# A change to a kernel

A Trainium2 kernel in raw Bass. Each change is traced through the code before it is run; then its result is given, and at the end why.

## The inputs

The reference program's inputs, by name, type and shape:

~~~text
x: float32 [16, 256, 512]
ctx_2048: float32 [16, 256, 512]
L0_xattn_ssm_kernel: float32 [32, 512]
L0_xattn_D: float32 [32]
L0_ffn_router_w: float32 [16, 512]
L0_ffn_router_bias: float32 [16]
L0_ffn_Wu: float32 [16, 512, 256]
L0_ffn_Wg: float32 [16, 512, 256]
L0_ffn_Wd: float32 [16, 256, 512]
L0_ffn_Su: float32 [1, 512, 512]
L0_ffn_Sg: float32 [1, 512, 512]
L0_ffn_Sd: float32 [1, 512, 512]
~~~

## The kernel

This version passes the check below. Parts that the changes do not touch are left out, as marked.

~~~python
from contextlib import ExitStack, contextmanager
import concourse.bass as bass
from concourse import mybir
ALU = mybir.AluOpType
ACT = mybir.ActivationFunctionType
F32 = mybir.dt.float32
F32R = mybir.dt.float32r
U32 = mybir.dt.uint32
I32 = mybir.dt.int32
AX_X = mybir.AxisListType.X
P = 128
EPS = 1e-5
# ... lines 13 to 28 left out
class Shapes:
    def __init__(self, x, taps, router, wu):
        self.B, self.S, self.L = x.shape
        self.H = taps.shape[0]
        self.C = self.S // self.H
        self.T = self.B * self.S
        self.LC = self.L // P
        self.TT = self.T // P
        self.E = router.shape[0]
        self.F = wu.shape[2]
        self.HB = self.B // HALVES
        self.HT = self.HB * self.S // P
        self.CE = self.C + self.C // 2
        self.ND = self.C // 2 + 1
        self.NP = self.C * (self.C + 1) // 2
        self.R = 2 * P
# ... lines 45 to 47 left out
def prepare(nc, sh, taps, skip, router, taps_rev, router_T, ident, eps):
    H, L, LC, RB, E = sh.H, sh.L, sh.LC, sh.RB, sh.E
    with ExitStack() as ctx:
# ... lines 51 to 58 left out
        added = take("skip_added")
# ... lines 60 to 63 left out
        ps = ctx.enter_context(nc.psum_tensor("router_turned", [P, LC, E], F32))
        block = ctx.enter_context(nc.Block())
        @block.sync
        def _(sp):
# ... lines 68 to 70 left out
            sp.wait_ge(added, 1)
# ... lines 72 to 83 left out
            for c in range(LC):
                last = nc.tensor.transpose(ps[:, c, :], router_rows[:, c::LC], ident[0:E, 0:E])
            last.then_inc(router_turned, 1)
        @block.vector
        def _(dve):
            nc.vector.memset(eps[:, :], EPS)
            nc.vector.memset(rev[:, L:RB], 0.0).then_inc(cleared, 1)
            dve.wait_ge(loaded, 16)
            nc.vector.tensor_copy(rev[:, 0:L], raw[:, ::-1]).then_inc(turned, 1)
            dve.wait_ge(turned, 1)
            dve.wait_ge(cleared, 1)
            dve.wait_ge(d_loaded, 16)
            nc.vector.tensor_tensor(rev[:, L - 1:L], rev[:, L - 1:L], d[:, :], ALU.add).then_inc(added, 1)
            dve.wait_ge(router_turned, 1)
            nc.vector.tensor_copy(router_T[:, :, :], ps[:, :, :])
def change_rows(nc, sh, leaving, entering, x, ctx_rows, cT, qT, oT, x_mid, x_mid_normed, router_T, logits, ident, eps):
    L, LC, HB, H, C, CE, E = sh.L, sh.LC, sh.HB, sh.H, sh.C, sh.CE, sh.E
    U = 4
    NK = sh.S // P
    heads = P // C
    STEPS = sh.HT // U
    here = f"rows{leaving}{entering}"
    with ExitStack() as ctx:
        take = ctx.enter_context(phase_semaphores(nc))
        def sb(name, shape):
            return ctx.enter_context(nc.sbuf_tensor(f"{name}_{here}", shape, F32))
        def ps(name, shape=(P, L)):
            return ctx.enter_context(nc.psum_tensor(f"{name}_{here}", list(shape), F32))
        def sem(name):
            return take(f"{name}_{here}")
        def sems(name):
            return [sem(f"{name}{u}") for u in range(U)]
        if entering is not None:
            xin, cin, xn = sb("x_in", [P, U, L]), sb("c_in", [P, U, L]), sb("x_in_normed", [P, U, L])
            stats, mv, std, rstd = (sb("in_stats", [P, U, 6]), sb("in_mean_var", [P, U, 2]),
                                    sb("in_std", [P, U, 1]), sb("in_rstd", [P, U, 1]))
            psC, psX = [ps(f"turned_c{k}") for k in range(2)], [ps(f"turned_x{k}") for k in range(2)]
            x_loaded, c_loaded = sems("x_loaded"), sems("c_loaded")
            stats_done, mean_done, std_done, rstd_done = sem("stats"), sem("mean"), sem("std"), sem("rstd")
            x_normed, c_turned, x_turned = sem("x_normed"), sem("c_turned"), sem("x_turned")
            c_kept, x_kept = sem("c_kept"), sem("x_kept")
        if leaving is not None:
            l_x, l_mid, l_xn, packed = sb("x_out", [P, U, L]), sb("x_mid", [P, U, L]), sb("mid_normed", [P, U, L]), sb("packed", [P, 2, L])
            l_stats, l_mv, l_std, l_rstd = (sb("out_stats", [P, U, 6]), sb("out_mean_var", [P, U, 2]),
                                            sb("out_std", [P, U, 1]), sb("out_rstd", [P, U, 1]))
            xT = sb("mid_T", [P, 2, LC * P])
            psO = [ps(f"rows{k}") for k in range(2)]
            psT, psL = ps("mid_turned"), ps("logits", (P, U * E))
            l_loaded, mid_stored, normed_stored = sems("l_loaded"), sems("mid_stored"), sems("normed_stored")
            pack_done, o_turned, added = sem("pack"), sem("o_turned"), sem("added")
            l_stats_done, l_mean_done, l_std_done, l_rstd_done = sem("l_stats"), sem("l_mean"), sem("l_std"), sem("l_rstd")
            normed, l_turned = sem("normed"), sem("l_turned")
            xT_kept, logits_done, logits_kept = sem("xT_kept"), sem("logits"), sem("logits_kept")
        holds = sem("holds")
        block = ctx.enter_context(nc.Block())
        def rows(half, i, u):
            return bass.ds(i * (U * P) + (half * sh.HT + u) * P, P)
        def place(t, i, u):
            v = t[:, :].rearrange("p (c n) -> p c n", c=LC)
            v = v[:, :, bass.ds(i * (U // NK * H * CE) + (u // NK * H + u % NK * heads) * CE, heads * CE)]
            return v.rearrange("p c (h r) -> p c h r", r=CE)
        def keep(copy, t, src, i, u, done):
            d, s = place(t, i, u), src[:, :].rearrange("p (c h r) -> p c h r", c=LC, r=C)
            copy(d[:, :, :, 0:C], s)
# ... lines 148 to 312 stand in the diff
    GS = H * CE
    N = HB * NP
    ZR = gathered.shape[0] // (HALVES * (H // 2) * P)
    with ExitStack() as ctx:
        take = ctx.enter_context(phase_semaphores(nc))
        def sb(name, shape):
            return [ctx.enter_context(nc.sbuf_tensor(f"{name}{k}_conv{half}", shape, F32)) for k in range(2)]
        def sem(name):
            return take(f"{name}_conv{half}")
        traw, toep = sb("taps_rows", [P, L]), sb("toeplitz", [P, L])
        kv = sb("row_products", [P, G * NP])
        z = sb("terms", [P, G * C * C])
        y = [ctx.enter_context(nc.psum_tensor(f"conv_out{k}_{half}", [P, LC, 512], F32)) for k in range(2)]
        t_loaded = [sem(f"t_loaded{k}") for k in range(2)]
        prod_done = sem("prod_done")
        t_ready, conv_done, terms_done = sem("t_ready"), sem("conv_done"), sem("terms_done")
        folded, summed, holds = sem("folded"), sem("summed"), sem("holds")
        cleared, filled = sem("cleared"), sem("filled")
        ZERO_ROWS = gathered.shape[0] // (HALVES * (H // 2) * ZR)
        slots = gathered.rearrange("(n z) d -> n (z d)", z=ZR)
        zero = ctx.enter_context(nc.sbuf_tensor(f"zeros_conv{half}", [ZERO_ROWS, ZR * L], F32))
        block = ctx.enter_context(nc.Block())
        FULL = (ND - 1) * C
        def head(t, h, pattern, row=0, chunk=0):
            v = t[:, bass.ds(h * CE + (row + chunk * HB * GS), CE - row)]
            return bass.AP(tensor=v.tensor, offset=v.offset, ap=[list(v.ap[0])] + pattern)
        def terms(k):
            return z[k][:, :].rearrange("p (g t j) -> p g t j", t=C, j=C)
        @block.sync
        def _(sp):
            with sp.Fori(0, H // 2) as i:
                for k in range(2):
                    sp.wait_ge(t_ready, i * 2 + k + 1)
                    src = bass.AP(tensor=taps_rev.tensor, offset=taps_rev[bass.ds(i * 2 + k, 1), :].offset, ap=[[1, P], [1, L]])
                    sp.dma_start(traw[k][:, :], src).then_inc(t_loaded[k], 16)
        @block.gpsimd
        def _(pool):
            pool.sem_inc(folded, 2)
            def products(h, k):
                pool.wait_ge(conv_done, h + 1)
                each = kv[k][:, :].rearrange("p (g r) -> p g r", r=NP)
                nc.gpsimd.tensor_tensor(
                    each[:, :, 0:FULL].rearrange("p g (d j) -> p g d j", j=C),
                    head(cT, h, [[GS, G], [0, ND - 1], [1, C]]), head(cT, h, [[GS, G], [1, ND - 1], [1, C]]), ALU.mult)
                nc.gpsimd.tensor_tensor(each[:, :, FULL:NP], head(cT, h, [[GS, G], [1, C // 2]]),
                                        head(cT, h, [[GS, G], [1, C // 2]], C // 2), ALU.mult).then_inc(prod_done, 1)
            def fold(h, k):
                pool.wait_ge(terms_done, h + 3)
                nc.gpsimd.tensor_tensor(terms(k)[:, :, 0:C - ND, :], terms(k)[:, :, 0:C - ND, :],
                                        terms(k)[:, :, ND:C, :], ALU.add).then_inc(folded, 1)
            products(0, 0)
            products(1, 1)
            with pool.Fori(0, H // 2 - 1) as i:
                for k in range(2):
                    products(i * 2 + 2 + k, k)
                    fold(i * 2 + k, k)
            fold(H - 2, 0)
            fold(H - 1, 1)
        @block.scalar
        def _(act):
            act.sem_inc(t_ready, 2)
            act.wait_ge(cleared, 1)
            with act.Fori(0, H // 2) as i:
                for k in range(2):
# ... lines 377 to 379 left out
                act.dma_start(slots[bass.ds(i * ZERO_ROWS + half * (H // 2) * ZERO_ROWS, ZERO_ROWS), :],
# ... lines 381 to 383 left out
        def _(pe):
            pe.sem_inc(conv_done, 2)
            with pe.Fori(0, H // 2) as i:
# ... lines 387 to 397 left out
        def _(dve):
            dve.sem_inc(terms_done, 2)
            nc.vector.memset(zero[:, :], 0.0).then_inc(cleared, 1)
            dve.sem_inc(summed, 2)
            def multiply(h, k):
                dve.wait_ge(conv_done, h + 3)
                dve.wait_ge(summed, h + 1)
                zt = z[k][:, :].rearrange("p (c b t j) -> p c b t j", c=LC, b=HB, j=C)
                each = y[k][:, :, 0:N].rearrange("p c (b r) -> p c b r", r=NP)
                for c in range(LC):
                    q = head(qT, h, [[GS, HB], [1, ND - 1], [1, C]], 0, c)
                    nc.vector.tensor_tensor(zt[:, c, :, 0:ND - 1, :], each[:, c, :, 0:FULL].rearrange("p b (d j) -> p b d j", j=C), q, ALU.mult)
                for row, other in ((0, C // 2), (C // 2, 0)):
                    q = head(qT, h, [[HB * GS, LC], [GS, HB], [1, C // 2]], other)
                    nc.vector.tensor_tensor(zt[:, :, :, ND - 1, row:row + C // 2], each[:, :, :, FULL:NP], q, ALU.mult)
                for d in range(1, ND - 1):
                    for lo, hi, off in ((0, C - d, d), (C - d, C, d - C)):
                        q = head(qT, h, [[HB * GS, LC], [GS, HB], [1, hi - lo]], lo)
                        last = nc.vector.tensor_tensor(zt[:, :, :, ND - 1 + d, lo + off:hi + off], each[:, :, :, d * C + lo:d * C + hi], q, ALU.mult)
                last.then_inc(terms_done, 1)
            def add_up(h, k):
                dve.wait_ge(folded, h + 3)
                dve.sem_inc(holds, 1)
                nc.vector.tensor_reduce(head(qT, h, [[GS, G], [1, C]]),
                                        terms(k)[:, :, 0:ND, :].rearrange("p g t j -> p g j t"), AX_X, ALU.add).then_inc(summed, 1)
            multiply(0, 0)
            with dve.Fori(0, H // 2 - 1) as i:
# ... lines 425 to 431 left out
def routing(nc, sh, logits, bias, slots, weights, tile_expert, shared, s_hi, s_lo):
    E, TT, NT, R = sh.E, sh.TT, sh.NT, sh.R
    with ExitStack() as ctx:
        take = ctx.enter_context(phase_semaphores(nc))
        def sb(name, shape, dt=F32):
            return ctx.enter_context(nc.sbuf_tensor(f"{name}_route", shape, dt))
        def sem(name):
            return take(f"{name}_route")
        bias_b = sb("bias", [P, E])
# ... lines 441 to 448 left out
        ones, before = sb("ones", [P, P]), sb("before", [P, P])
# ... lines 450 to 454 left out
        KT = sh.T // R
# ... lines 456 to 464 left out
        psC = ctx.enter_context(nc.psum_tensor("counts_sum_route", [P, E * TT], F32))
# ... lines 466 to 471 left out
        lg = logits[:, :].rearrange("p (t e) -> p t e", e=E)
        @block.sync
        def _(sp):
            sp.dma_start(bias_b[:, :], bias.rearrange("(a e) -> a e", a=1).partition_broadcast(P).rearrange("p a e -> p (a e)")).then_inc(bias_loaded, 16)
# ... lines 476 to 478 left out
        def _(pool):
# ... lines 480 to 486 left out
            for n in range(len(shared)):
                pool.wait_ge(w_hi_done, n + 1)
                nc.gpsimd.tensor_tensor(s_lo[n][:, :, :], stage[n][:, :, :], f32(s_hi[n][:, :, :]), ALU.subtract)
# ... lines 490 to 497 left out
        def _(pe):
# ... lines 499 to 502 left out
            nc.tensor.matmul(psC[:, :], ones[:, :], flat, start=True, stop=True).then_inc(counted, 1)
        @block.vector
        def _(dve):
# ... lines 506 to 513 left out
            then(v.tensor_tensor(choice[:, :, :], lg, bias_b[:, :].unsqueeze(1).to_broadcast([P, TT, E]), ALU.add))
# ... lines 515 to 528 left out
            v.tensor_tensor(both[:, :, :], hot[:, 0, :, :], hot[:, 1, :, :], ALU.add).then_inc(both_done, 1)
            then(v.tensor_reduce(peak[:, :], lg, AX_X, ALU.max))
            v.tensor_tensor(shifted[:, :, :], lg, peak[:, :].unsqueeze(2).to_broadcast([P, TT, E]), ALU.subtract).then_inc(shift_done, 1)
            dve.wait_ge(exp_done, 1)
            then(v.tensor_reduce(total[:, :], expd[:, :, :], AX_X, ALU.add))
            then(v.reciprocal(inverse[:, :], total[:, :]))
            then(v.tensor_tensor(score[:, :, :], expd[:, :, :], inverse[:, :].unsqueeze(2).to_broadcast([P, TT, E]), ALU.mult))
            for k in range(2):
                last = v.tensor_tensor(picked[:, k, :, :], hot[:, k, :, :], score[:, :, :].rearrange("p t e -> p e t"), ALU.mult)
            then(last)
            for k in range(2):
                last = v.tensor_reduce(kept[:, k, :], picked[:, k, :, :].rearrange("p e t -> p t e"), AX_X, ALU.add)
            then(last)
            then(v.tensor_tensor(kept_sum[:, :], kept[:, 0, :], kept[:, 1, :], ALU.add))
            then(v.reciprocal(kept_inv[:, :], kept_sum[:, :]))
            then(v.tensor_tensor(weights[:, :, :], kept[:, :, :], kept_inv[:, :].unsqueeze(1).to_broadcast([P, 2, TT]), ALU.mult))
            dve.wait_ge(counted, 1)
            then(v.tensor_copy(counts[:, :, :], psC[:, :].rearrange("p (e t) -> p e t", t=TT)))
            then(v.tensor_tensor_scan(upto[:, :, :].rearrange("p e t -> p (e t)"), ones_row[:, :],
                                      counts[:, :, :].rearrange("p e t -> p (e t)"), 0.0, ALU.mult, ALU.add))
            then(v.tensor_tensor(rank[:, :, :], upto[:, :, :], counts[:, :, :], ALU.subtract))
            then(v.tensor_tensor(count[:, :], upto[:, :, TT - 1], rank[:, :, 0], ALU.subtract))
            then(v.tensor_scalar(full[:, :, :], step_at[:, 0:KT].unsqueeze(1).to_broadcast([P, E, KT]), float(R), None, ALU.mult))
            then(v.tensor_tensor(full[:, :, :], count[:, :].unsqueeze(2).to_broadcast([P, E, KT]), full[:, :, :], ALU.is_gt))
            then(v.tensor_reduce(tiles[:, :], full[:, :, :], AX_X, ALU.add))
            then(v.tensor_tensor_scan(tiles_upto[:, :], ones_row[:, 0:E], tiles[:, :], 0.0, ALU.mult, ALU.add))
            then(v.tensor_tensor(origin[:, :], tiles_upto[:, :], tiles[:, :], ALU.subtract))
            then(v.tensor_scalar(origin[:, :], origin[:, :], float(R), None, ALU.mult))
            then(v.tensor_tensor(origin[:, :], origin[:, :], rank[:, :, 0], ALU.subtract))
            then(v.tensor_tensor(rank[:, :, :], rank[:, :, :], psB[:, :].rearrange("p (e t) -> p e t", t=TT), ALU.add))
            then(v.tensor_tensor(rank[:, :, :], rank[:, :, :], origin[:, :].unsqueeze(2).to_broadcast([P, E, TT]), ALU.add))
            for k in range(2):
                last = v.tensor_tensor(picked[:, k, :, :], hot[:, k, :, :], rank[:, :, :], ALU.mult)
            then(last)
            for k in range(2):
                last = v.tensor_reduce(slot_f[:, k, :], picked[:, k, :, :].rearrange("p e t -> p t e"), AX_X, ALU.add)
# ... lines 565 to 568 left out
            then(v.tensor_reduce(owner_f[:, :], owner[:, :, :], AX_X, ALU.add))
            then(v.tensor_scalar(owner_f[:, :], owner_f[:, :], float(E - 1), None, ALU.min))
            then(v.tensor_copy(tile_expert[:, :], owner_f[0:1, :]))
def experts(nc, sh, gathered, results, tile_expert, wu, wg, wd, ident):
    L, LC, F, R, NT, E = sh.L, sh.LC, sh.F, sh.R, sh.NT, sh.E
    FC = F // P
    RT = R // P
    with ExitStack() as ctx:
        take = ctx.enter_context(phase_semaphores(nc))
        def pair(name, shape, dt=F32):
            return [ctx.enter_context(nc.sbuf_tensor(f"{name}{k}_expert", shape, dt)) for k in range(2)]
# ... lines 580 to 586 left out
        rows = pair("rows", [P, RT, L])
# ... lines 588 to 591 left out
        psT = ctx.enter_context(nc.psum_tensor("turned_expert", [P, LC, R], F32))
        psU = ctx.enter_context(nc.psum_tensor("up_expert", [P, FC * R], F32))
        psG = ctx.enter_context(nc.psum_tensor("gate_expert", [P, FC * R], F32))
# ... lines 595 to 607 left out
        def tiles(eng, first, last, body):
            with eng.Fori(0, (last - first) // 2) as i:
                for k in range(2):
                    body(i * 2 + (first + k), (first + k) % 2)
        @block.sync
        def _(sp):
            for k in range(2):
                sp.sem_inc(stored[k], 16)
            def load(j, s):
                sp.wait_ge(turned, j + 1)
                sp.dma_start(rows[s][:, :, :], gat[bass.ds(j, 1)].rearrange("j p r d -> (j p) r d")).then_inc(rows_loaded[s], 16)
                e = sp.value_load(tile_expert[0:1, bass.ds(j, 1)], min_val=0, max_val=E - 1)
                sp.wait_ge(up_lo_done, j + 1)
                for n, w in enumerate((wuv, wgv)):
                    sp.dma_start(up_raw[s][:, n, :, :].rearrange("p c n -> p (c n)"),
                                 w[bass.ds(e, 1)].rearrange("e p n -> (e p) n")).then_inc(up_loaded[s], 16)
                sp.wait_ge(dn_lo_done, j + 1)
                sp.dma_start(dn_raw[s][:, :, :].rearrange("p c n -> p (c n)"),
                             wdv[bass.ds(e, 1)].rearrange("e p n -> (e p) n")).then_inc(dn_loaded[s], 16)
            def store(j, s):
                sp.wait_ge(copied, j + 3)
                sp.dma_start(res[bass.ds(j, 1)].rearrange("j p r d -> (j p) r d"), out[s][:, :, :]).then_inc(stored[s], 16)
            load(0, 0)
            load(1, 1)
            load(2, 0)
            def body(j, s):
                load(j + 3, 1 - s)
                store(j, s)
            tiles(sp, 0, NT - 4, body)
            load(NT - 1, 1)
            for j in range(NT - 4, NT):
                store(j, j % 2)
# ... lines 640 to 642 left out
        def _(act):
            act.sem_inc(silu_done, 1)
            act.sem_inc(copied, 2)
            def split_up(j, s):
# ... lines 647 to 650 left out
                nc.scalar.activation(xhi[s][:, :, :], psT[:, :, :], ACT.Copy).then_inc(x_hi, 1)
# ... lines 652 to 660 left out
            def copy_out(j, s):
                act.wait_ge(down_done, j + 3)
                act.wait_ge(stored[s], (j - s) * 8 + 16)
                nc.scalar.copy(out[s][:, :, :], psY[s][:, :, :]).then_inc(copied, 1)
# ... lines 665 to 668 left out
            def body(j, s, ahead=True):
                if ahead:
                    split_up(j + 2, s)
                split_down(j + 1, 1 - s)
                hidden(j + 1, 1 - s)
                copy_out(j, s)
            tiles(act, 0, NT - 2, body)
            body(NT - 2, 0, False)
            copy_out(NT - 1, 1)
        @block.vector
        def _(dve):
            dve.sem_inc(h_done, 1)
            dve.sem_inc(up_lo_done, 2)
            dve.sem_inc(dn_lo_done, 2)
            dve.sem_inc(x_lo, 1)
            def split_up(j, s):
                dve.wait_ge(up_hi_done, j + 1)
                nc.vector.tensor_tensor(up_lo[s][:, :, :, :].rearrange("p n c f -> p (n c f)"),
                                        up_raw[s][:, :, :, :].rearrange("p n c f -> p (n c f)"),
                                        f32(up_hi[s][:, :, :, :].rearrange("p n c f -> p (n c f)")), ALU.subtract).then_inc(up_lo_done, 1)
                dve.wait_ge(x_hi, j + 1)
                nc.vector.tensor_tensor(xlo[s][:, :, :], psT[:, :, :], f32(xhi[s][:, :, :]), ALU.subtract).then_inc(x_lo, 1)
            def split_down(j, s):
                dve.wait_ge(dn_hi_done, j + 1)
                nc.vector.tensor_tensor(dn_lo[s][:, :, :], dn_raw[s][:, :, :], f32(dn_hi[s][:, :, :]), ALU.subtract).then_inc(dn_lo_done, 1)
            def hidden(j, s):
                dve.wait_ge(silu_done, j + 2)
                dve.wait_ge(gate_done, j + 1)
                nc.vector.tensor_tensor(h[s][:, :], psG[:, :], gate[s][:, :], ALU.mult).then_inc(h_done, 1)
# ... lines 698 to 701 left out
            def body(j, s, ahead=True):
                if ahead:
                    split_up(j + 2, s)
                split_down(j + 1, 1 - s)
                hidden(j + 1, 1 - s)
            tiles(dve, 0, NT - 2, body)
            body(NT - 2, 0, False)
        @block.gpsimd
        def _(pool):
            def body(j, s):
                pool.wait_ge(h_hi, j + 1)
                nc.gpsimd.tensor_tensor(hlo[s][:, :], h[s][:, :], f32(hhi[s][:, :]), ALU.subtract).then_inc(h_lo, 1)
            tiles(pool, 0, NT, body)
        @block.tensor
        def _(pe):
            pe.sem_inc(turned, 2)
            pe.sem_inc(down_done, 2)
            def turn(j, s):
                pe.wait_ge(rows_loaded[s], (j - s) * 8 + 16)
                pe.wait_ge(x_lo, j + 1)
                for r in range(RT):
                    for c in range(LC):
                        last = nc.tensor.transpose(psT[:, c, r * P:(r + 1) * P], rows[s][:, r, c::LC], ident[:, :])
                last.then_inc(turned, 1)
# ... lines 726 to 745 left out
            turn(0, 0)
            turn(1, 1)
            up(0, 0)
            def body(j, s, ahead=True):
                if ahead:
                    turn(j + 2, s)
                up(j + 1, 1 - s)
                down(j, s)
            tiles(pe, 0, NT - 2, body)
            body(NT - 2, 0, False)
            down(NT - 1, 1)
def shared_half(nc, sh, half, x_mid, x_normed, w_hi, w_lo, base, gathered, results, slots, weights, out, ident):
    L, LC, R = sh.L, sh.LC, sh.R
    FS = w_hi[0].shape[2]
    FC = FS // P
    RT = R // P
    NT = sh.T // 2 // R
    TH = sh.TT // 2
    last_half = half == 1
    with ExitStack() as ctx:
        take = ctx.enter_context(phase_semaphores(nc))
        def one(name, shape, dt=F32):
            return ctx.enter_context(nc.sbuf_tensor(f"{name}_sh{half}", shape, dt))
        def pair(name, shape, dt=F32):
            return [one(f"{name}{k}", shape, dt) for k in range(2)]
        def ps(name, shape):
            return ctx.enter_context(nc.psum_tensor(f"{name}_sh{half}", shape, F32))
# ... lines 773 to 776 left out
        rows = pair("rows", [P, RT, L])
# ... lines 778 to 780 left out
        xm, total = pair("x_mid", [P, RT, L]), pair("sum", [P, RT, L])
        psT, psU, psG = ps("turned", [P, LC, R]), ps("up", [P, FC * R]), ps("gate", [P, FC * R])
# ... lines 783 to 800 left out
        def tiles(eng, first, last, body):
            with eng.Fori(0, (last - first) // 2) as i:
                for k in range(2):
                    body(i * 2 + (first + k), (first + k) % 2)
        def rows_of(t, j, which=half):
            return t[bass.ds(j * R + which * NT * R, R), :].rearrange("(r p) d -> p r d", p=P)
        @block.sync
        def _(sp):
            for k in range(2):
                sp.sem_inc(stored[k], 16)
                if last_half:
                    sp.sem_inc(old_stored[k], 16)
            def load(j, s):
                sp.wait_ge(turned, j + 1)
                sp.dma_start(rows[s][:, :, :], rows_of(x_normed, j)).then_inc(rows_loaded[s], 16)
            def load_late(j, s):
                sp.wait_ge(summed, j + 1)
                sp.dma_start(xm[s][:, :, :], rows_of(x_mid, j)).then_inc(xm_loaded[s], 16)
# ... lines 819 to 821 left out
            def store(j, s):
                if last_half:
                    sp.wait_ge(old_finished, j + 1)
                    sp.dma_start(rows_of(out, j, 0), old_total[s][:, :, :]).then_inc(old_stored[s], 16)
                    sp.wait_ge(finished, j + 1)
                else:
                    sp.wait_ge(summed, j + 3)
                sp.dma_start(rows_of(out if last_half else base, j), total[s][:, :, :]).then_inc(stored[s], 16)
# ... lines 830 to 833 left out
            def body(j, s):
                load(j + 3, 1 - s)
                load_late(j + 1, 1 - s)
                store(j, s)
# ... lines 838 to 848 left out
        def _(pool):
            if not last_half:
                def fetch(t):
                    if t >= NB:
                        pool.wait_ge(sent[t % NB], 32 * (t // NB))
                    pool.dma_start(row[t % NB][:, :], x_normed[t * P:(t + 1) * P, :]).then_inc(row_loaded[t % NB], 16)
# ... lines 855 to 863 left out
                for k in range(NB):
                    pool.wait_ge(sent[k], 32 * (sh.TT // NB))
            else:
                for j in range(NT):
                    for y, loaded, read, t0 in ((old_res, old_loaded, old_finished, 0), (res, res_loaded, finished, TH)):
                        if j >= 2:
                            pool.wait_ge(read, j - 1)
                        for r in range(RT):
                            for k in range(2):
                                at = slots[:, k, t0 + j * RT + r:t0 + j * RT + r + 1]
                                pool.indirect_dma_start(out=y[j % 2][:, 2 * r + k, :], out_offset=None, in_=results,
                                                        in_offset=bass.IndirectOffsetOnAxis(ap=at, axis=0)).then_inc(loaded[j % 2], 16)
        @block.scalar
        def _(act):
            act.sem_inc(silu_done, 1)
            def high(j, s):
                act.wait_ge(turned, j + 3)
                nc.scalar.activation(xhi[s][:, :, :], psT[:, :, :], ACT.Copy).then_inc(x_hi, 1)
# ... lines 882 to 889 left out
            def body(j, s):
                high(j + 2, s)
                hidden(j + 1, 1 - s)
# ... lines 893 to 895 left out
        def _(dve):
            dve.sem_inc(h_done, 1)
            dve.sem_inc(x_lo, 1)
            dve.sem_inc(summed, 2)
            if last_half:
                dve.sem_inc(old_partial, 2)
            def low(j, s):
                dve.wait_ge(x_hi, j + 1)
                nc.vector.tensor_tensor(xlo[s][:, :, :], psT[:, :, :], f32(xhi[s][:, :, :]), ALU.subtract).then_inc(x_lo, 1)
            def hidden(j, s):
                dve.wait_ge(silu_done, j + 2)
                dve.wait_ge(gate_done, j + 1)
                nc.vector.tensor_tensor(h[s][:, :], psG[:, :], gate[s][:, :], ALU.mult).then_inc(h_done, 1)
                dve.wait_ge(h_hi, j + 1)
                nc.vector.tensor_tensor(hlo[s][:, :], h[s][:, :], f32(hhi[s][:, :]), ALU.subtract).then_inc(h_lo, 1)
# ... lines 911 to 922 left out
            def sums(j, s):
                dve.wait_ge(down_done, j + 1)
                dve.wait_ge(xm_loaded[s], (j - s) * 8 + 16)
                if last_half:
                    nc.vector.tensor_tensor(acc[:, :, :], psY[:, :, :], xm[s][:, :, :], ALU.add).then_inc(summed, 1)
# ... lines 928 to 933 left out
                else:
                    dve.wait_ge(stored[s], (j - s) * 8 + 16)
                    nc.vector.tensor_tensor(total[s][:, :, :], psY[:, :, :], xm[s][:, :, :], ALU.add).then_inc(summed, 1)
# ... lines 937 to 939 left out
            def body(j, s):
                low(j + 2, s)
                hidden(j + 1, 1 - s)
                if last_half:
                    old_rows(j, s)
                sums(j, s)
# ... lines 946 to 952 left out
        def _(pe):
            pe.sem_inc(turned, 2)
            def turn(j, s):
                pe.wait_ge(rows_loaded[s], (j - s) * 8 + 16)
                pe.wait_ge(x_lo, j + 1)
                for r in range(RT):
                    for c in range(LC):
                        last = nc.tensor.transpose(psT[:, c, r * P:(r + 1) * P], rows[s][:, r, c::LC], ident[:, :])
                last.then_inc(turned, 1)
# ... lines 962 to 983 left out
            def body(j, s):
                turn(j + 2, s)
                up(j + 1, 1 - s)
                down(j, s)
# ... lines 988 to 991 left out
def program(nc, x, context, taps, skip, router, bias, wu, wg, wd, su, sg, sd, out):
    sh = Shapes(x, taps, router, wu)
    rows, context_rows = x.rearrange("b s l -> (b s) l"), context.rearrange("b s l -> (b s) l")
# ... lines 995 to 998 left out
    x_mid, x_normed, base = dram("x_mid", (sh.T, sh.L)), dram("x_mid_normed", (sh.T, sh.L)), dram("base", (sh.T // 2, sh.L))
    gathered, results = dram("gathered", (sh.NT * sh.R, sh.L)), dram("results", (sh.NT * sh.R, sh.L))
    with ExitStack() as ctx:
        def sb(name, shape, dt=F32, scope=ctx):
            return scope.enter_context(nc.sbuf_tensor(name, shape, dt))
        ident, eps, router_T = sb("identity", [P, P]), sb("eps", [P, 1]), sb("router_T", [P, sh.LC, sh.E])
        logits = sb("logits", [P, sh.TT * sh.E])
        prepare(nc, sh, taps, skip, router, taps_rev, router_T, ident, eps)
        with ExitStack() as attention:
            cT, qT0, qT1 = (sb(name, [P, sh.LC * sh.HB * sh.H * sh.CE], F32, attention) for name in ("cT", "qT0", "qT1"))
# ... lines 1009 to 1037 left out
~~~

## The check

Each version is built for the chip and then run in the instruction-level simulator with its race detector on. The run must end, and the outputs must be finite and agree with the reference within bounds. A version can fail by a data race, a semaphore race, a deadlock, NaN or inf, wrong values, a read of memory that it has not written, or a refusal by the build. The simulator fills memory that was never written with NaN and refuses most reads of bytes that still belong to an earlier tile.

## Change 1, to the kernel above

~~~diff
--- before.py
+++ after.py
@@ -148,165 +148,190 @@
             copy(d[:, :, :, C:CE], s[:, :, :, 0:CE - C]).then_inc(done, 1)
         @block.sync
         def _(sp):
-            def load(i):
+            def body(a, b):
+                if a is not None:
+                    for u in range(U):
+                        if leaving is not None:
+                            sp.wait_ge(added, a * U + u + 1)
+                            sp.dma_start(l_x[:, u, :], x[rows(leaving, a, u), :]).then_inc(l_loaded[u], 16)
+                    for u in range(U):
+                        if entering is not None:
+                            sp.wait_ge(c_turned, a * U + u + 1)
+                            sp.dma_start(cin[:, u, :], ctx_rows[rows(entering, a, u), :]).then_inc(c_loaded[u], 16)
                 for u in range(U):
-                    n = i * U + u
-                    if leaving is not None:
-                        sp.wait_ge(added, n + 1)
-                        sp.dma_start(l_x[:, u, :], x[rows(leaving, i, u), :]).then_inc(l_loaded[u], 16)
-                    if entering is not None:
-                        sp.wait_ge(x_normed, n + 1)
-                        sp.dma_start(xin[:, u, :], x[rows(entering, i, u), :]).then_inc(x_loaded[u], 16)
-                        sp.wait_ge(c_turned, n + 1)
-                        sp.dma_start(cin[:, u, :], ctx_rows[rows(entering, i, u), :]).then_inc(c_loaded[u], 16)
-            def store(i):
-                for u in range(U):
-                    sp.wait_ge(added, i * U + u + 1 + U)
-                    sp.dma_start(x_mid[rows(leaving, i, u), :], l_mid[:, u, :]).then_inc(mid_stored[u], 16)
-                for u in range(U):
-                    sp.wait_ge(normed, i * U + u + 1)
-                    sp.dma_start(x_mid_normed[rows(leaving, i, u), :], l_xn[:, u, :]).then_inc(normed_stored[u], 16)
-            if leaving is None:
-                with sp.Fori(0, STEPS) as i:
-                    load(i)
-            else:
+                    if a is not None and entering is not None:
+                        sp.wait_ge(x_normed, a * U + u + 1)
+                        sp.dma_start(xin[:, u, :], x[rows(entering, a, u), :]).then_inc(x_loaded[u], 16)
+                    if b is not None and leaving is not None:
+                        sp.wait_ge(normed, b * U + u + 1)
+                        sp.dma_start(x_mid_normed[rows(leaving, b, u), :], l_xn[:, u, :]).then_inc(normed_stored[u], 16)
+                if a is not None and leaving is not None:
+                    for u in range(U):
+                        sp.wait_ge(added, a * U + u + 1 + U)
+                        sp.dma_start(x_mid[rows(leaving, a, u), :], l_mid[:, u, :]).then_inc(mid_stored[u], 16)
+            if leaving is not None:
                 for u in range(U):
                     sp.sem_inc(mid_stored[u], 16)
                     sp.sem_inc(normed_stored[u], 16)
-                load(0)
-                with sp.Fori(0, STEPS - 1) as i:
-                    load(i + 1)
-                    store(i)
-                store(STEPS - 1)
+            body(0, None)
+            with sp.Fori(0, STEPS - 1) as i:
+                body(i + 1, i)
+            if leaving is not None:
+                body(None, STEPS - 1)
                 for u in range(U):
                     sp.wait_ge(mid_stored[u], 16 * (STEPS + 1))
                     sp.wait_ge(normed_stored[u], 16 * (STEPS + 1))
         @block.scalar
         def _(act):
+            def pack(a, u):
+                act.wait_ge(o_turned, a * U + u - 1 + U)
+                nc.scalar.copy(packed[:, u % 2, :].rearrange("p (c h r) -> p c h r", c=LC, r=C),
+                               place(oT, a, u)[:, :, :, 0:C]).then_inc(pack_done, 1)
+            def body(a, b):
+                if a is not None and leaving is not None:
+                    pack(a, 0)
+                for u in range(U):
+                    if a is not None and leaving is not None and u + 1 < U:
+                        pack(a, u + 1)
+                    if b is not None and leaving is not None:
+                        act.wait_ge(l_turned, b * U + u + 1 + U)
+                        nc.scalar.copy(xT[:, u % 2, :], psT[:, :]).then_inc(xT_kept, 1)
+                    if a is not None and entering is not None:
+                        act.wait_ge(c_turned, a * U + u + 1 + U)
+                        keep(nc.scalar.copy, cT, psC[u % 2], a, u, c_kept)
+                if a is not None and entering is not None:
+                    act.wait_ge(mean_done, a + 1)
+                    nc.scalar.activation(std[:, :, :], mv[:, :, 1:2], ACT.Sqrt, bias=eps[:, :]).then_inc(std_done, 1)
+                if a is not None and leaving is not None:
+                    act.wait_ge(l_mean_done, a + 1)
+                    nc.scalar.activation(l_std[:, :, :], l_mv[:, :, 1:2], ACT.Sqrt, bias=eps[:, :]).then_inc(l_std_done, 1)
+                if b is not None and leaving is not None:
+                    act.wait_ge(logits_done, b + 1)
+                    nc.scalar.copy(logits[:, bass.ds(b * (U * E) + leaving * sh.HT * E, U * E)], psL[:, :]).then_inc(logits_kept, 1)
             if entering is not None:
                 act.sem_inc(c_kept, 2)
             if leaving is not None:
                 act.sem_inc(xT_kept, 1)
                 act.sem_inc(logits_kept, 1)
-            with act.Fori(0, STEPS) as i:
-                for u in range(U):
-                    n = i * U + u
-                    if leaving is not None:
-                        act.wait_ge(o_turned, n - 1 + U)
-                        nc.scalar.copy(packed[:, u % 2, :].rearrange("p (c h r) -> p c h r", c=LC, r=C),
-                                       place(oT, i, u)[:, :, :, 0:C]).then_inc(pack_done, 1)
-                    if entering is not None:
-                        act.wait_ge(c_turned, n + 1 + U)
-                        keep(nc.scalar.copy, cT, psC[u % 2], i, u, c_kept)
-                if entering is not None:
-                    act.wait_ge(mean_done, i + 1)
-                    nc.scalar.activation(std[:, :, :], mv[:, :, 1:2], ACT.Sqrt, bias=eps[:, :]).then_inc(std_done, 1)
-                if leaving is not None:
-                    act.wait_ge(l_mean_done, i + 1)
-                    nc.scalar.activation(l_std[:, :, :], l_mv[:, :, 1:2], ACT.Sqrt, bias=eps[:, :]).then_inc(l_std_done, 1)
-                if leaving is not None:
-                    for u in range(U):
-                        act.wait_ge(l_turned, i * U + u + 1 + U)
-                        nc.scalar.copy(xT[:, u % 2, :], psT[:, :]).then_inc(xT_kept, 1)
-                    act.wait_ge(logits_done, i + 1)
-                    nc.scalar.copy(logits[:, bass.ds(i * (U * E) + leaving * sh.HT * E, U * E)], psL[:, :]).then_inc(logits_kept, 1)
+            body(0, None)
+            with act.Fori(0, STEPS - 1) as i:
+                body(i + 1, i)
+            if leaving is not None:
+                body(None, STEPS - 1)
         @block.vector
         def _(dve):
+            def statistics(src, st, m, seen, out, a):
+                for u in range(U):
+                    last = nc.vector.bn_stats(st[:, u, :], src(u))
+                last.then_inc(seen, 1)
+                dve.wait_ge(seen, a + 1)
+                dve.sem_inc(holds, 1)
+                for u in range(U):
+                    last = nc.vector.bn_aggr(m[:, u, :], st[:, u, :])
+                last.then_inc(out, 1)
+            def norms(b):
+                if entering is not None:
+                    dve.wait_ge(std_done, b + 1)
+                    nc.vector.reciprocal(rstd[:, :, :], std[:, :, :]).then_inc(rstd_done, 1)
+                if leaving is not None:
+                    dve.wait_ge(l_std_done, b + 1)
+                    nc.vector.reciprocal(l_rstd[:, :, :], l_std[:, :, :]).then_inc(l_rstd_done, 1)
+                for u in range(U):
+                    n = b * U + u
+                    if leaving is not None:
+                        dve.wait_ge(l_rstd_done, b + 1)
+                        dve.wait_ge(l_turned, n + 1)
+                        dve.wait_ge(normed_stored[u], b * 16 + 16)
+                        nc.vector.tensor_scalar(l_xn[:, u, :], l_mid[:, u, :], l_mv[:, u, 0:1], l_rstd[:, u, :],
+                                                ALU.subtract, ALU.mult).then_inc(normed, 1)
+                    if entering is not None:
+                        dve.wait_ge(rstd_done, b + 1)
+                        dve.wait_ge(x_turned, n + 1)
+                        nc.vector.tensor_scalar(xn[:, u, :], xin[:, u, :], mv[:, u, 0:1], rstd[:, u, :],
+                                                ALU.subtract, ALU.mult).then_inc(x_normed, 1)
+            def keep_x(b, u):
+                dve.wait_ge(x_turned, b * U + u + 1 + U)
+                keep(nc.vector.tensor_copy, qT, psX[u % 2], b, u, x_kept)
+            def body(a, b):
+                if b is not None:
+                    norms(b)
+                for u in range(U):
+                    if a is not None and leaving is not None:
+                        dve.wait_ge(o_turned, a * U + u + 1 + U)
+                        dve.wait_ge(l_loaded[u], a * 16 + 16)
+                        dve.wait_ge(mid_stored[u], a * 16 + 16)
+                        if b is not None:
+                            dve.wait_ge(normed, b * U + u + 1)
+                        nc.vector.tensor_tensor(l_mid[:, u, :], psO[u % 2][:, :], l_x[:, u, :], ALU.add).then_inc(added, 1)
+                    if b is not None and entering is not None and u >= 2:
+                        keep_x(b, u - 2)
+                if a is not None and entering is not None:
+                    for u in range(U):
+                        dve.wait_ge(x_loaded[u], a * 16 + 16)
+                    if b is not None:
+                        dve.wait_ge(x_normed, b * U + 2 * U)
+                    statistics(lambda u: xin[:, u, :], stats, mv, stats_done, mean_done, a)
+                if a is not None and leaving is not None:
+                    dve.wait_ge(added, a * U + 2 * U)
+                    statistics(lambda u: l_mid[:, u, :], l_stats, l_mv, l_stats_done, l_mean_done, a)
+                if b is not None and entering is not None:
+                    keep_x(b, U - 2)
+                    keep_x(b, U - 1)
             if entering is not None:
                 dve.sem_inc(x_normed, U)
                 dve.sem_inc(x_kept, 2)
             if leaving is not None:
                 dve.sem_inc(added, U)
-            def statistics(src, st, m, seen, out, i):
-                for u in range(U):
-                    last = nc.vector.bn_stats(st[:, u, :], src(u))
-                last.then_inc(seen, 1)
-                dve.wait_ge(seen, i + 1)
-                dve.sem_inc(holds, 1)
-                for u in range(U):
-                    last = nc.vector.bn_aggr(m[:, u, :], st[:, u, :])
-                last.then_inc(out, 1)
-            with dve.Fori(0, STEPS) as i:
-                if entering is not None:
-                    for u in range(U):
-                        dve.wait_ge(x_loaded[u], i * 16 + 16)
-                    statistics(lambda u: xin[:, u, :], stats, mv, stats_done, mean_done, i)
-                if leaving is not None:
-                    for u in range(U):
-                        n = i * U + u
-                        dve.wait_ge(o_turned, n + 1 + U)
-                        dve.wait_ge(l_loaded[u], i * 16 + 16)
-                        dve.wait_ge(mid_stored[u], i * 16 + 16)
-                        nc.vector.tensor_tensor(l_mid[:, u, :], psO[u % 2][:, :], l_x[:, u, :], ALU.add).then_inc(added, 1)
-                    dve.wait_ge(added, i * U + 2 * U)
-                    statistics(lambda u: l_mid[:, u, :], l_stats, l_mv, l_stats_done, l_mean_done, i)
-                if entering is not None:
-                    dve.wait_ge(std_done, i + 1)
-                    nc.vector.reciprocal(rstd[:, :, :], std[:, :, :]).then_inc(rstd_done, 1)
-                if leaving is not None:
-                    dve.wait_ge(l_std_done, i + 1)
-                    nc.vector.reciprocal(l_rstd[:, :, :], l_std[:, :, :]).then_inc(l_rstd_done, 1)
-                for u in range(U):
-                    n = i * U + u
-                    if entering is not None:
-                        dve.wait_ge(rstd_done, i + 1)
-                        dve.wait_ge(x_turned, n + 1)
-                        nc.vector.tensor_scalar(xn[:, u, :], xin[:, u, :], mv[:, u, 0:1], rstd[:, u, :],
-                                                ALU.subtract, ALU.mult).then_inc(x_normed, 1)
-                    if leaving is not None:
-                        dve.wait_ge(l_rstd_done, i + 1)
-                        dve.wait_ge(l_turned, n + 1)
-                        dve.wait_ge(normed_stored[u], i * 16 + 16)
-                        nc.vector.tensor_scalar(l_xn[:, u, :], l_mid[:, u, :], l_mv[:, u, 0:1], l_rstd[:, u, :],
-                                                ALU.subtract, ALU.mult).then_inc(normed, 1)
-                if entering is not None:
-                    for u in range(U):
-                        dve.wait_ge(x_turned, i * U + u + 1 + U)
-                        keep(nc.vector.tensor_copy, qT, psX[u % 2], i, u, x_kept)
+            body(0, None)
+            with dve.Fori(0, STEPS - 1) as i:
+                body(i + 1, i)
+            body(None, STEPS - 1)
         @block.tensor
         def _(pe):
             def turn(out, src, done):
                 for c in range(LC):
                     last = nc.tensor.transpose(out[:, c * P:(c + 1) * P], src(c), ident[:, :])
                 last.then_inc(done, 1)
+            def route(b, u):
+                pe.wait_ge(xT_kept, b * U + u + 2)
+                for c in range(LC):
+                    last = nc.tensor.matmul(psL[:, u * E:(u + 1) * E], xT[:, u % 2, c * P:(c + 1) * P],
+                                            router_T[:, c, :], start=c == 0, stop=c == LC - 1)
+                return last
+            def body(a, b):
+                if b is not None and leaving is not None:
+                    pe.wait_ge(logits_kept, b + 1)
+                for u in range(U):
+                    if a is not None and leaving is not None:
+                        pe.wait_ge(pack_done, a * U + u + 1)
+                        pe.wait_ge(added, a * U + u - 1 + U)
+                        turn(psO[u % 2], lambda c: packed[:, u % 2, c * P:(c + 1) * P], o_turned)
+                    if b is not None and leaving is not None:
+                        pe.wait_ge(normed, b * U + u + 1)
+                        pe.wait_ge(xT_kept, b * U + u + 1)
+                        turn(psT, lambda c: l_xn[:, u, c::LC], l_turned)
+                        if u:
+                            route(b, u - 1)
+                    if a is not None and entering is not None:
+                        pe.wait_ge(c_loaded[u], a * 16 + 16)
+                        pe.wait_ge(c_kept, a * U + u + 1)
+                        turn(psC[u % 2], lambda c: cin[:, u, c * P:(c + 1) * P], c_turned)
+                    if b is not None and leaving is not None and u == U - 1:
+                        route(b, u).then_inc(logits_done, 1)
+                    if b is not None and entering is not None:
+                        pe.wait_ge(x_normed, b * U + u + 1 + U)
+                        pe.wait_ge(x_kept, b * U + u + 1)
+                        turn(psX[u % 2], lambda c: xn[:, u, c * P:(c + 1) * P], x_turned)
             if entering is not None:
                 pe.sem_inc(c_turned, U)
                 pe.sem_inc(x_turned, U)
             if leaving is not None:
                 pe.sem_inc(o_turned, U)
                 pe.sem_inc(l_turned, U)
-            with pe.Fori(0, STEPS) as i:
-                for u in range(U):
-                    n = i * U + u
-                    if leaving is not None:
-                        pe.wait_ge(pack_done, n + 1)
-                        pe.wait_ge(added, n - 1 + U)
-                        turn(psO[u % 2], lambda c: packed[:, u % 2, c * P:(c + 1) * P], o_turned)
-                    if entering is not None:
-                        pe.wait_ge(c_loaded[u], i * 16 + 16)
-                        pe.wait_ge(c_kept, n + 1)
-                        turn(psC[u % 2], lambda c: cin[:, u, c * P:(c + 1) * P], c_turned)
-                if entering is not None:
-                    for u in range(U):
-                        n = i * U + u
-                        pe.wait_ge(x_normed, n + 1 + U)
-                        pe.wait_ge(x_kept, n + 1)
-                        turn(psX[u % 2], lambda c: xn[:, u, c * P:(c + 1) * P], x_turned)
-                if leaving is not None:
-                    def route(u):
-                        pe.wait_ge(xT_kept, i * U + u + 2)
-                        for c in range(LC):
-                            last = nc.tensor.matmul(psL[:, u * E:(u + 1) * E], xT[:, u % 2, c * P:(c + 1) * P],
-                                                    router_T[:, c, :], start=c == 0, stop=c == LC - 1)
-                        return last
-                    pe.wait_ge(logits_kept, i + 1)
-                    for u in range(U):
-                        pe.wait_ge(normed, i * U + u + 1)
-                        pe.wait_ge(xT_kept, i * U + u + 1)
-                        turn(psT, lambda c: l_xn[:, u, c::LC], l_turned)
-                        if u:
-                            route(u - 1)
-                    route(U - 1).then_inc(logits_done, 1)
+            body(0, None)
+            with pe.Fori(0, STEPS - 1) as i:
+                body(i + 1, i)
+            body(None, STEPS - 1)
 def long_convolution(nc, sh, half, taps_rev, cT, qT, gathered):
     L, LC, HB, H, C, CE, ND, NP = sh.L, sh.LC, sh.HB, sh.H, sh.C, sh.CE, sh.ND, sh.NP
     G = LC * HB
~~~

### Trace

1. Hunks in order.
- SP: `load`/`store` become `body(a, b)`. Touches l_x, cin, xin, l_xn and l_mid DMAs; waits on added, c_turned, x_normed, normed.
- ACT: `pack` is hoisted one `u` ahead. xT copies of step b sit between c copies of step a, and std, l_std and the logits copy follow. Touches packed, psT, psC, psL.
- DVE: `norms(b)` comes first, then adds of a mixed with `keep_x(b, u-2)`, statistics of a, and the last two keeps. New waits on normed and x_normed.
- PE: turns of a and of b and `route` are interleaved per u, on psO, psT, psC, psX, psL.
- All four peel a prologue `body(0, None)`. DVE and PE always run `body(None, STEPS - 1)`; SP and ACT only if leaving.
- No tensor or shape changes, so no space sum is needed.

2. SP counts. added starts at U=4. In `body(0, None)` the l_x load waits added >= u+1, at most 4, so it goes. c_turned and x_normed also start at 4, so the cin and xin loads go. The mid store waits `a * U + u + 1 + U` = 5+u, the add of (0,u). At a=1, l_x waits 5+u, so add (0,u) has read the slot. cin waits c_turned 5+u, turn (0,u). xin waits x_normed 5+u, the norm of (0,u); the `bn_stats` read of xin lies earlier on DVE behind a met wait on `seen`. The normed store waits b*4+u+1 with normed starting at 0: right. The tail `body(None, STEPS - 1)` stores b=STEPS-1, and the final waits 16*(STEPS+1) match one seed plus STEPS stores.

3. Is every x and context load made once when leaving is None? The prologue loads step 0 and the loop loads 1..STEPS-1. ACT keeps c for the same a values. DVE and PE still run the tail with b=STEPS-1, so the last norm, psX turn and keep happen. Nothing is dropped.

4. DVE: could `bn_aggr` of step a overwrite mv while `norms(b)` still reads it? The new line `dve.wait_ge(x_normed, b * U + 2 * U)` equals seed 4 plus all (b+1)*4 norms, so the readers have finished. ACT's read of mv for b is covered by std_done, awaited in `norms`. The stats tile read by the previous `bn_aggr` is covered through mean_done, then ACT, then std_done.

5. Same question for l_mid and l_mv. Add (a,u) overwrites l_mid[:, u], which `norms(b)` reads; `dve.wait_ge(normed, b * U + u + 1)` stands before each add, so all four are met before the l_mv aggregation. The mid store of b is awaited by `mid_stored[u]` at a*16+16 (a=1: 32, seed plus one store). The `bn_stats` read of l_mid in step b was closed by its `seen` wait. rstd and l_rstd are rewritten in `norms(b+1)`, after those same waits. For std, ACT writes step a only after mean_done a+1, which DVE raises after rstd_done b+1 was met.

6. xn and l_xn. xn of n is written after x_turned >= n+1 with seed 4, so turn n-4 is done. l_xn likewise waits l_turned n+1 and normed_stored b*16+16. Read-after-write of rstd is held by the rstd_done wait, and of l_mid by the earlier `added >= a*U+2U`.

7. PE slots. psO[u%2] of n waits added >= n-1+4, so add n-2 is done. psC waits c_kept >= n+1 with seed 2, so keep n-2 is done. psX has the same shape with x_kept. psT waits xT_kept >= n+1 with seed 1, so copy n-1 is done. `route(b, u)` waits n+2, copy n. All counts stand.

8. Can ACT overwrite xT[u%2] while route (b,u-2) reads it? ACT waits l_turned n+1+4, turn (b,u). PE issues route (b,u-2) in trip u-1, before turn (b,u), and the Trainium skill's tensor engine page states that matmuls complete in program order. The u=0 copy of b follows route (b-1,2) by the same chain. Closed.

9. psL groups. Each route is still an unbroken `start`..`stop` run over c, with turns only between groups. The PSUM page says a starting matmul clears bits, not data, over its bank, so finished columns survive. logits_kept >= b+1 guards reuse of psL. Which banks the tensors get is not printed; psT being read while route writes psL was already possible in the old order, so no new pairing appears there. psO against psC reads was possible before too.

10. packed. `pack(a, u)` waits o_turned >= n-1+4, so turn n-2, the last reader of that slot, is done. Hoisting by one u: pack(a,1) needs turn (a-1,3); pack(a,2), issued in trip 1, needs (a,0); pack(a,3) needs (a,1). PE turns (a,0) with pack(a,0), which ACT gives first. No circle here.

11. Deadlock, middle trip a=2, b=1, both halves active. DVE `norms(1)` needs std_done 2 and l_std_done 2 (end of ACT `body(1,0)`), normed_stored 32 (SP `body(1,0)`), and l_turned and x_turned up to 8 (PE `body(1,0)`). PE's psX turn (0,3) in that body needs keep (0,1), which DVE did at u=3 of `body(1,0)`. ACT's end there needs mean 2, whose xin(1) load waits only `norms(0)`. All lie in earlier bodies.

12. Inside that trip, PE u=0: psO (2,0) needs pack; psT (1,0) needs the norm; psC (2,0) needs cin(2), released by step 1 turns; psX (1,0) needs keep (0,2), done at the end of DVE `body(1,0)`. PE u=2: psO (2,2) needs add (2,0); psX (1,2) needs keep (1,0), which DVE issues after add (2,2). Of that PE trip, add (2,2) needs only the psO turns up to (2,2), issued earlier. u=3 is alike: psX (1,3) needs keep (1,1), after add (2,3).

13. ACT in that trip: u=1 waits o_turned (2,0), then psT (1,1), which PE issues after xT copy (1,0) and pack (2,1), both given at u=0. u=3: PE does psC (2,3) and then route (1,3), needing xT (1,3), which ACT gives before its c copy (2,3). The logits copy comes after std of a, needing DVE statistics of a, which need xin(2) and the adds and stand in DVE order behind `norms(1)` and keeps (1,0) and (1,1), whose psX turns PE issues at u=0 and u=1. PE's next `logits_kept` wait comes after this body. No cycle.

14. Tail: `body(None, STEPS-1)` on DVE runs norms, keep 0 and 1 at u=2,3, then 2 and 3. PE psX u=2 needs keep 0; DVE reaches it with no add in front. ACT does four xT copies and logits. It ends.

15. qT and oT aliasing: the call lines are left out. Even were they one tensor, keep (b,u) follows pack (b,u) through o_turned, added and the norms. cT is written only by ACT keeps.

16. New indices: `(i + 1) * U + u` and plain integers through `bass.ds` are forms that `load(i + 1)` and `load(0)` used. Each counter still has one producing engine, and each DMA semaphore has one transfer in flight per u, its consumer having waited for the last one.

17. Forecast: no fault found. The riskiest new access is the add into l_mid[:, u] right after `norms(b)`, closed by `dve.wait_ge(normed, b * U + u + 1)`; next is mv, closed by the x_normed wait. A pass is expected.

Verdict before the run: it passes the check (chance of passing: 88 in 100).

### Result

The version passed the check.

## Why change 1 passed

A near version failed with a data race:

~~~text
RaceCondition: Single-core race (core 0)
WRITE(x_mid_rows01) without proper synchronization with prior op READ(x_mid_rows01) which is DVE instruction #529, but this WRITE is only synchronized with DVE instructions through #528.
[cut]
~~~

From that version to this one:

~~~diff
--- before.py
+++ after.py
@@ -261,4 +261,6 @@
                         dve.wait_ge(l_loaded[u], a * 16 + 16)
                         dve.wait_ge(mid_stored[u], a * 16 + 16)
+                        if b is not None:
+                            dve.wait_ge(normed, b * U + u + 1)
                         nc.vector.tensor_tensor(l_mid[:, u, :], psO[u % 2][:, :], l_x[:, u, :], ALU.add).then_inc(added, 1)
                     if b is not None and entering is not None and u >= 2:
@@ -267,4 +269,6 @@
                     for u in range(U):
                         dve.wait_ge(x_loaded[u], a * 16 + 16)
+                    if b is not None:
+                        dve.wait_ge(x_normed, b * U + 2 * U)
                     statistics(lambda u: xin[:, u, :], stats, mv, stats_done, mean_done, a)
                 if a is not None and leaving is not None:
~~~

The tightest place is the add of step a, which rewrites `l_mid[:, u, :]` soon after `norms(b)` reads it on the same engine. The line `dve.wait_ge(normed, b * U + u + 1)` holds it: `normed` starts at 0, so the wait is met only once norm (b,u) has completed.

The near version lacks that line. Its message names a WRITE to `x_mid_rows01`, which is `l_mid`, against a READ by DVE #529, with order proved only through #528. The reader is likely the `l_xn` norm of that u, the writer likely the add.

The other waits do not cover it. `l_loaded` and `mid_stored` lead back to the add of step b. `o_turned` leads to the psO turn (a,u), which PE now issues before the psT turn (b,u), so at u=0 it carries `normed` for none of step b, and at u=1 only for (b,0). At u=2 and u=3 that turn has also waited on `added` for add (a,u-2), which stands after all of `norms(b)` in DVE order, so by the message's way of counting the gap lies at u=0 and u=1. In the passing kernel PE did all four psT turns of a step, each behind `normed`, before the next step's psO turns, so `o_turned` carried the order.

The deciding rule comes from the message: DVE program order alone does not order the read before the write. Harm from that race on a chip was not run.

The trace in hindsight. Step 5 decided it: it asked whether add (a,u) can overwrite `l_mid` under `norms(b)` and closed it with the `normed` wait, the line the near version lacks. It did not say why `o_turned` no longer gives this order. Step 9 rests on bank placement that is not printed, and step 15 on left-out call lines. The pass settles both for the simulator, and also the absence of a cycle argued in steps 10 to 14.

To carry over. When a software-pipelining rewrite reorders work on one engine, check each buffer that two instructions of another engine read and then rewrite: the order may have come through the first engine's old issue order, and then, unless another wait already carries it, needs its own wait or an explicit drain.
